# A change to a kernel

A Trainium2 kernel in raw Bass. Each change is traced through the code before it is run; then its result is given, and at the end why.

## The kernel

This version passes the check below. Parts that the changes do not touch are left out, as marked.

~~~python
import numpy as np
import concourse.bass as bass
import concourse.mybir as mybir
from concourse.alu_op_type import AluOpType as ALU
F32 = mybir.dt.float32
BF16 = mybir.dt.bfloat16
I32 = mybir.dt.int32
ACT = mybir.ActivationFunctionType
X = mybir.AxisListType.X
P = 128
B, L, D = 2, 1024, 128
T = B * L
NT = T // P
NTB = L // P
BLK = 512
NB = T // BLK
TPB = BLK // P
class Arena:
    def __init__(self, nc, words):
        self.t, self.words, self.top = nc.alloc_sbuf_tensor("arena", [P, words], F32), words, 0
    def reset(self):
        self.top = 0
    def take(self, shape, dtype=F32):
# ... lines 24 to 34 left out
class Count:
    def __init__(self, nc, name):
        self.sem, self.n = nc.alloc_semaphore(name), 0
    def on(self, instruction, by=1):
        instruction.then_inc(self.sem, by)
        self.n += by
        return self.n
class Core:
    def __init__(self, nc):
        self.nc, self.mem, self.named = nc, {}, {}
        self.pe, self.dve, self.act, self.pool, self.sp = nc.tensor, nc.vector, nc.scalar, nc.gpsimd, nc.sync
        self.own_dve, self.own_act, self.own_pool = (Count(nc, "own_" + n) for n in ("dve", "act", "pool"))
        self.loads = Count(nc, "loads")
        self.psum = nc.alloc_psum_tensor("psum", [P, 8, BLK], F32)
        self.turn = 0
# ... lines 50 to 60 left out
    def keep(self, name, shape, dtype=F32):
        self.mem[name] = self.nc.alloc_sbuf_tensor(name, shape, dtype)
    def sb(self, name, shape, dtype=F32):
        self.mem[name] = self.arena.take(shape, dtype)
        return self.mem[name]
    def load(self, name, source, shape, dtype=F32):
        self.loads.on(self.sp.dma_start(self.sb(name, shape, dtype)[:], source), 16)
# ... lines 68 to 70 left out
def norm_dve(c, x, eps, landed):
    dve, own, k = c.dve, c.own_dve, c.turn
    bn, mv, rs, xn = c.mem["bn"], c.mem["mv"], c.mem["rs"], c.mem["xn"]
# ... lines 74 to 87 left out
def norm_pe(c, banks):
    pe, ps, k, xn, ident = c.pe, c.psum, c.turn, c.mem["xn"], c.mem["ident"]
# ... lines 90 to 92 left out
            pe.wait_ge(c.sem("n_xnt"), NB * k + b - len(banks) + 1)
# ... lines 94 to 97 left out
    act, ps, k, rs = c.act, c.psum, c.turn, c.mem["rs"]
# ... lines 99 to 102 left out
        act.copy(out_at(b), ps[:, banks[b % len(banks)], :]).then_inc(c.sem("n_xnt"), 1)
# ... lines 104 to 109 left out
def logits_pe(c, name, weights):
    pe, ps, xnT, lt, S = c.pe, c.psum, c.mem["xnT"], c.mem["lt"], c.sem
    for b, bank in enumerate((0, 1, 3, 4)):
# ... lines 113 to 117 left out
        mm = pe.transpose(ps[:, 2, t * NE:(t + 1) * NE], lt[:, t // TPB, t % TPB * P:(t % TPB + 1) * P], c.mem["ident"][0:NE, 0:NE])
    mm.then_inc(S(name + "_lgt"), 1)
def logits_dve(c, name):
    for b, bank in enumerate((0, 1, 3, 4)):
        c.dve.wait_ge(c.sem(name + "_lg"), b + 1)
        c.dve.tensor_copy(c.mem["lt"][:, b, :], c.psum[0:NE, bank, :]).then_inc(c.sem(name + "_lt"), 1)
def route_pe(c, name, top):
    pe, ps, s, S = c.pe, c.psum, c.mem, c.sem
# ... lines 126 to 131 left out
    step = 2 * TPB
# ... lines 133 to 141 left out
def route_dve(c, name, bias, top):
    s, dve, own, ps, S = c.mem, c.dve, c.own_dve, c.psum, c.sem
# ... lines 144 to 147 left out
        dve.tensor_copy(s["values"][:, 0:2, k * NT:(k + 1) * NT], s["number"][:])
# ... lines 149 to 166 left out
    before, total = ps[:, 3, 0:NT * NE], ps[:, 4, 0:NT * NE]
# ... lines 168 to 180 left out
    step = 1
    while step <= NT:
        dve_step(c, dve.tensor_tensor(b[:, NT:2 * NT + 1, :], a[:, NT:2 * NT + 1, :],
                                      a[:, NT - step:2 * NT + 1 - step, :], ALU.add))
        a, b, step = b, a, 2 * step
    count = a[:, 2 * NT, :].unsqueeze(2).broadcast_to([P, NE, NT])
    more, tiles, begin, end, below = (s[n] for n in ("more", "tiles", "begin", "end", "below"))
    dve_step(c, dve.tensor_tensor(more[:], count, s["mult"][:].unsqueeze(1).broadcast_to([P, NE, NT]), ALU.is_gt))
# ... lines 189 to 206 left out
    n, TC, values = tiles_of(top), top * NT, s["values"]
    flat = lambda v: v.rearrange("p k t -> p (k t)")
    if top == 2:
        dve.wait_ge(S(name + "_gexp"), 1)
        g, rest = s["g"], s["rest"]
        part = lambda c0: values[:, c0, :].rearrange("p (k t) -> p k t", k=top)
# ... lines 213 to 221 left out
    step = 2 * TPB
# ... lines 223 to 231 left out
    after, owner, expert = s["after"], s["owner"], s["expert"]
# ... lines 233 to 263 left out
        self.t, self.pair, self.slot, self.turn = s - lag, (k - lag) % 2, (k - lag) % SLOTS, turn + (k - lag) // SLOTS
# ... lines 265 to 267 left out
def experts_pe(c, name, top, gated):
    pe, ps, m, S = c.pe, c.psum, c.mem, c.sem
    n, ident, wup, wdown = tiles_of(top), m["ident"], m["e_up"], m["e_down"]
# ... lines 271 to 281 left out
    def step(turn, k):
        x0, u, g, d = (Lag(turn, k, lag, n) for lag in range(4))
        if u.there:
            e = expert_of(c, pe, u.t)
            pe.wait_ge(copied, u.t + 1)
            pe.sem_inc(S("unread"), 1)
            pe.matmul(ps[:, u.pair, :], xt[:, u.pair, :], merged(wup[:, bass.ds(e, 1), 0:F]), start=True, stop=True).then_inc(up, 1)
        if not gated and x0.there:
            turn_x(turn, k)
        if d.there:
            ed = bass.ds(expert_of(c, pe, d.t), 1) if gated else slice(0, 1)
            pe.wait_ge(ready, d.t + 1)
            pe.wait_ge(hcopied, d.t + 1)
            pe.sem_inc(S("unread"), 1)
            for f in range(FC):
                mm = pe.matmul(ps[:, 5 + 2 * d.pair, 0:P], ht[:, f * P:(f + 1) * P], merged(wdown[:, ed, f * P:(f + 1) * P]),
                               start=f == 0, stop=f == FC - 1)
            mm.then_inc(down, 1)
        if g.there:
            pe.wait_ge(hidden, g.t + 1)
            for f in range(FC):
                mm = pe.transpose(ps[:, 4, f * P:(f + 1) * P], h[:, g.pair, f * P:(f + 1) * P], ident[:])
            mm.then_inc(hturned, 1)
        if gated and x0.there:
            turn_x(turn, k)
        if gated and u.there:
            pe.matmul(ps[:, 2 + u.pair, :], xt[:, u.pair, :], merged(wup[:, bass.ds(e, 1), F:2 * F]),
                      start=True, stop=True).then_inc(again, 1)
    steps(pe, n, step)
def experts_dve(c, name, top, gated):
    dve, ps, m, S = c.dve, c.psum, c.mem, c.sem
# ... lines 313 to 327 left out
    def step(turn, k):
        x0, u, g, d = (Lag(turn, k, lag, n) for lag in range(4))
        if not gated and u.there:
            e = expert_of(c, dve, u.t)
            dve.wait_ge(up, u.t + 1)
            dve.sem_inc(S("unread"), 1)
            dve.tensor_tensor(sg[:, u.pair, :], ps[:, u.pair, :], merged(m["e_bias"][:, bass.ds(e, 1), :]), ALU.add).then_inc(hidden, 1)
        if not gated and x0.there:
            turn_x(turn, k, x0)
        if d.there:
            if d.begun:
                dve.wait_ge(stored[d.slot], 16 * d.turn)
                dve.sem_inc(S("unread"), 1)
            dve.tensor_copy(m["e_to"][:, d.slot:d.slot + 1], m["target"][:, bass.ds(d.t, 1)]).then_inc(aimed, 1)
            dve.wait_ge(down, d.t + 1)
            yp = ps[:, 5 + 2 * d.pair, 0:P]
            if gated:
                dve.tensor_scalar(y[:, d.slot, :], yp, m["gate"][:, bass.ds(d.t, 1)], None, ALU.mult).then_inc(ready, 1)
            else:
                dve.tensor_copy(y[:, d.slot, :], yp).then_inc(ready, 1)
        if gated and x0.there:
            turn_x(turn, k, x0)
        if gated and u.there:
            dve.wait_ge(again, u.t + 1)
            dve.wait_ge(acted, u.t + 1)
            dve.tensor_tensor(h[:, u.pair, :], sg[:, u.pair, :], ps[:, 2 + u.pair, :], ALU.mult).then_inc(hidden, 1)
# ... lines 354 to 356 left out
def experts_act(c, name, top, gated):
    act, ps, m, S = c.act, c.psum, c.mem, c.sem
# ... lines 359 to 361 left out
    def step(turn, k):
        u, g = Lag(turn, k, 1, n), Lag(turn, k, 2, n)
        if u.there and gated:
            act.wait_ge(up, u.t + 1)
            act.activation(sg[:, u.pair, :], ps[:, u.pair, :], ACT.Silu).then_inc(acted, 1)
        if u.there and not gated:
            act.wait_ge(hidden, u.t + 1)
            act.activation(h[:, u.pair, :], sg[:, u.pair, :], ACT.Gelu).then_inc(acted, 1)
        if g.there:
            act.wait_ge(hturned, g.t + 1)
            act.copy(ht[:], ps[:, 4, :]).then_inc(hcopied, 1)
    steps(act, n, step)
def experts_pool(c, name, top, gated, src, dst):
    pool, m, S = c.pool, c.mem, c.sem
# ... lines 376 to 379 left out
    add = dict(compute_op=ALU.add) if gated else {}
# ... lines 381 to 386 left out
        pool.sem_inc(S("unread"), 1)
        index = bass.IndirectOffsetOnAxis(ap=m["e_from"][:, k:k + 1], axis=0)
        pool.indirect_dma_start(xs[:, k, :], None, src, index).then_inc(landed[k], 16)
    def scatter(turn, k, d):
# ... lines 391 to 394 left out
        pool.sem_inc(S("unread"), 1)
        pool.wait_ge(ready, d.t + 3)
        pool.sem_inc(S("unread"), 1)
        index = bass.IndirectOffsetOnAxis(ap=m["e_to"][:, d.slot:d.slot + 1], axis=0)
        pool.indirect_dma_start(dst, index, y[:, d.slot, :], None, **add).then_inc(stored[d.slot], 16)
    def step(turn, k):
        x0, d = Lag(turn, k, 0, n), Lag(turn, k, 3, n)
        if not gated and x0.there and x0.more:
            gather(x0.t + SLOTS, k)
        if d.there:
            scatter(turn, k, d)
        if gated and x0.there and x0.more:
            gather(x0.t + SLOTS, k)
# ... lines 408 to 410 left out
def results_sp(c, name, top, rows):
    for k in range(SLOTS):
        c.sp.wait_ge(c.sem(f"{name}_stored{k}"), 16 * (tiles_of(top) // SLOTS))
    for n in range(NB):
        at = slice(n * TPB, (n + 1) * TPB)
        c.sp.dma_start(c.mem["e_back"][:, at, :],
                       rows[n * BLK:(n + 1) * BLK].rearrange("(t p) d -> p t d", p=P)).then_inc(c.sem(f"{name}_back{n}"), 16)
def sorted_memory(c, w, top, up):
    n = tiles_of(top)
    for name, shape in (("lower", [P, NE * NE]), ("mult", [P, NT]), ("lanes", [P, P])):
# ... lines 421 to 426 left out
    for name, shape in (("lo", [P, NT, NE]), ("rank", [P, NT, NE]),
                        ("first", [P, NT, NE]), ("second", [P, NT, NE]), ("sel", [P, NT, NE]), ("pick", [P, NT, NE]),
                        ("l1", [P, NT]), ("l2", [P, NT]), ("g1", [P, NT]), ("g2", [P, NT]), ("ones", [P, P]),
                        ("scan0", [P, 2 * NT + 1, NE]), ("scan1", [P, 2 * NT + 1, NE]), ("more", [P, NE, NT]),
                        ("tiles", [P, NE]), ("begin", [P, NE]), ("end", [P, NE]), ("below", [P, NE, NE]),
                        ("row", [P, NT, NE]), ("pick2", [P, top, NT, NE]), ("rowf", [P, top, NT]),
# ... lines 433 to 439 left out
    for name, shape in (("cmp", [P, NT, NE, NE]), ("eq", [P, NT, NE, NE]), ("lower_b", [P, NE * NE]), ("at_lane", [P, top * NT, P]), ("at_tile", [P, top * NT, n]), ("carry", [P, top * NT, C, n]),
                        ("values", [P, C, top * NT]), ("lanes_b", [P, P]), ("tiles_b", [P, n]), ("lane_b", [P, top, NT]),
                        ("tile_b", [P, top, NT])):
        c.sb(name, shape, BF16)
    for name, shape in (("rest", [P, 2, top, NT]), ("found", [P, C, n])):
# ... lines 445 to 462 left out
def rows_out_sp(c, name, k):
    c.sp.wait_ge(c.sem("n_row"), NT * (c.turn + 1))
    c.sp.dma_start(c.rows_x[k].rearrange("(t p) d -> p t d", p=P), c.mem["xn"][:]).then_inc(c.sem(name + "_rows"), 16)
# ... lines 466 to 471 left out
def ffn0_dve(c, x):
    dve, own = c.dve, c.own_dve
    norm_dve(c, x, 1e-5, None)
    dve.wait_ge(c.loads.sem, c.loads.n)
# ... lines 476 to 478 left out
    for n in range(NB):
        dve.wait_ge(c.sem(f"f0_back{n}"), 16)
        xb = x[:, n * TPB:(n + 1) * TPB, :]
        own.on(dve.tensor_tensor(xb, xb, c.mem["e_back"][:, n * TPB:(n + 1) * TPB, :], ALU.add))
def ffn0_pe(c):
    norm_pe(c, (6, 7))
    c.pe.wait_ge(c.loads.sem, c.loads.n)
# ... lines 486 to 506 left out
def ffn1_sp(c, w, x, out):
    for name in ("up", "down", "bias"):
        source = w["f1_" + name]
        c.sp.dma_start(c.mem["e_" + name][:], source.partition_broadcast(P) if name == "bias" else source).then_inc(c.sem("f1_weights"), 16)
# ... lines 511 to 517 left out
def ffn1_dve(c, x):
    m, dve, own, S = c.mem, c.dve, c.own_dve, c.sem
    bc = lambda v, k: m[v][:].unsqueeze(1).broadcast_to([P, k, D])
    norm_dve(c, x, 1e-5, None)
    dve.wait_ge(c.loads.sem, c.loads.n)
# ... lines 523 to 543 left out
    for n in range(NB):
        at = slice(n * TPB, (n + 1) * TPB)
        dve.wait_ge(S("f1_scaled"), n + 1)
        dve_step(c, dve.tensor_tensor(back[:, at, :], back[:, at, :], bc("f1_gamma", TPB), ALU.mult))
        dve.tensor_tensor(x[:, at, :], x[:, at, :], back[:, at, :], ALU.add).then_inc(S("f1_done"), 1)
def ffn1_act(c):
    m, act, S = c.mem, c.act, c.sem
    y, back, rs, off = m["xn"], m["e_back"], m["rs"], m["f1_off"]
# ... lines 552 to 556 left out
    for t in range(NT):
        z = act.activation(back[:, t, :], y[:, t, :], ACT.Identity, scale=rs[:, t:t + 1], bias=off[:, t:t + 1])
        if t % TPB == TPB - 1:
            z.then_inc(S("f1_scaled"), 1)
def ffn1_pe(c):
    norm_pe(c, (6, 7))
    c.pe.wait_ge(c.loads.sem, c.loads.n)
    logits_pe(c, "f1", c.mem["f1_rw"][:])
    route_pe(c, "f1", 1)
    experts_pe(c, "f1", 1, False)
def ffn1(c, w, x, out):
    ffn1_sp(c, w, x, out)
    ffn1_dve(c, x)
    ffn1_pe(c)
    ffn1_act(c)
    experts_pool(c, "f1", 1, False, c.rows_x[1], c.rows_y[1])
def ffn1_layout(a, out):
    out["f1_rw"] = a["L1_ffn_Wr"].T
    out["f1_up"] = a["L1_ffn_W1"].transpose(1, 0, 2)
    out["f1_bias"] = a["L1_ffn_b1"]
    out["f1_down"] = a["L1_ffn_Wo"].reshape(FC, P, D).transpose(1, 0, 2).reshape(P, 1, F)
    out["f1_bo"], out["f1_gamma"], out["f1_beta"] = a["L1_ffn_bo"], a["L1_ffn_gamma"], a["L1_ffn_beta"]
# ... lines 579 to 589 stand in the diff
    c.load("a1_bcol", w["a1_bcol"], [D, 4])
    c.load("a1_bv", w["a1_bv"].partition_broadcast(P), [P, D])
# ... lines 592 to 734 stand in the diff
                                 m["a1_sin"][:, lpos:lpos + BLK], ALU.add, ALU.mult).then_inc(S("a1_tt"), 1)
        dve.wait_ge(S("a1_tt"), n + 1)
# ... lines 737 to 783 stand in the diff
            sums[:, :, :, 0:HD], m["a1_rd"][:, k].unsqueeze(3).broadcast_to([P, NTB, HG, HD]),
            ALU.mult).then_inc(S("a1_at"), 1)
    dve.wait_ge(S("a1_biased"), 1)
# ... lines 787 to 920 stand in the diff
    attn1_act(c)
    attn1_dve(c, x)
    attn1_pool(c, x)
def attn1_layout(a, out):
    swap = np.arange(D).reshape(-1, 2)[:, ::-1].reshape(-1)
    for n in ("q", "k"):
        out[f"a1_w{n}"] = a[f"L1_attn_W{n}"].T
        out[f"a1_w{n}s"] = a[f"L1_attn_W{n}"][swap].T
    out["a1_wv"] = a["L1_attn_Wv"].T
    out["a1_wo"] = a["L1_attn_Wo"].T
    bq, bk = a["L1_attn_bq"], a["L1_attn_bk"]
    out["a1_bcol"] = np.stack([bq, bq[swap], bk, bk[swap]], 1)
    out["a1_bv"], out["a1_bo"] = a["L1_attn_bv"], a["L1_attn_bo"]
    f = np.float32
    inv = (f(1.0) / f(10000.0) ** (np.arange(0, HD, 2, dtype=f) / f(HD))).astype(f)
    ang = np.repeat(np.arange(L, dtype=f)[:, None] * inv[None, :], 2, axis=1).T
    sign = np.where(np.arange(HD) % 2 == 0, f(-1), f(1))[:, None]
    out["a1_cos"] = np.tile(np.cos(ang), (NH, 1)).astype(f)
    out["a1_sin"] = np.tile(np.sin(ang) * sign, (NH, 1)).astype(f)
H0, DK = 4, 32
CH = 32
NCH = L // CH
# ... lines 943 to 948 left out
BS, BU, BO = (slice(k * CH, (k + 1) * CH) for k in range(3))
FIRS = ((1, 0, 1), (2, 1, 2), (3, 3, 8))
UNITS = ((5,), (1, 2), (3, 0))
HEADS = [slice(32 * h, 32 * h + 32) for h in range(H0)]
def attn0_memory(c, w):
    for n, shape in (("w3", [D, 3, D]), ("bw", [D, D]), ("w1x", [D, D]), ("w1s", [P, D]), ("w2", [D, 24]),
                     ("b1", [D, 1]), ("tapc", [D, 2, 4]), ("ow", [D, D]), ("onorm", [D, 1]), ("fw1", [D, 1]), ("fw", [P, 44]),
# ... lines 956 to 1010 left out
def attn0_sp(c, scr_a, scr_t):
    sp, m, S = c.sp, c.mem, c.sem
# ... lines 1013 to 1015 left out
    for j in range(4):
        for g in range(H0):
            sp.dma_start(v4[32 * j:32 * j + 32, g, :, PAD + j:PAD + L],
                         br[32 * g:32 * g + 32, 5, :].rearrange("p (b t) -> p b t", b=B)[:, :, 0:L - j]).then_inc(S("a0_v4"), 16)
# ... lines 1020 to 1032 left out
def attn0_pool(c):
    pool, m, S = c.pool, c.mem, c.sem
    v4, kk, op, br, tmp = m["v4"], m["kk"], m["op"], m["br"], m["tmp"]
    pool.memset(op[:, NCH], 0.0).then_inc(S("a0_opz"), 1)
    pool.wait_ge(c.loads.sem, c.loads.n)
# ... lines 1038 to 1040 left out
    for b in range(B):
        pool.tensor_copy(op[:, 0:NCH, b, QT, :],
                         kk[:, 0, b * L:(b + 1) * L].rearrange("p (n i) -> p n i", i=CH)).then_inc(S("a0_qtok"), 1)
# ... lines 1044 to 1057 left out
def attn0_dve(c, x):
    dve, own, ps, m, S = c.dve, c.own_dve, c.psum, c.mem, c.sem
    bt, tt, op, br, kk, am, xnd, asub = (m[n] for n in ("bt", "tt", "op", "br", "kk", "am", "xnd", "asub"))
    z2, csum, sbuf, st, uh = (m[n] for n in ("z2", "csum", "sbuf", "st", "uh"))
# ... lines 1062 to 1067 left out
    dve.wait_ge(c.loads.sem, c.loads.n)
    dve.tensor_tensor(m["a0_wf"][:], m["a0_w3"][:, 0, :].unsqueeze(1).broadcast_to([D, 4, D]),
                      m["taps"], ALU.mult).then_inc(S("a0_wf"), 1)
    for n in range(NB):
# ... lines 1072 to 1075 left out
        for j in range(4):
            for s in range(2):
                tap, src, dst = m["a0_tapc"][:, s, j:j + 1], z2[:, s, b, t0 + j:t0 + j + BLK], csum[:, n % 2, s, :]
                if j == 0:
                    dve.tensor_scalar(dst, src, tap, None, ALU.mult).then_inc(S("a0_conv"), 1)
                else:
                    dve.wait_ge(S("a0_conv"), 8 * n + 2 * j + s - 1)
                    dve.scalar_tensor_tensor(dst, src, tap, dst, ALU.mult, ALU.add).then_inc(S("a0_conv"), 1)
    dve.wait_ge(S("a0_conv_out"), NB)
    dve_step(c, dve.tensor_scalar(bt[:], bt[:], 0.5, 0.5, ALU.mult, ALU.add))
    dve.tensor_tensor(m["a0_wfir"][:], m["a0_fw"][:].unsqueeze(2).broadcast_to([P, 44, 32]),
                      m["a0_diag"][:].unsqueeze(1).broadcast_to([P, 44, 32]), ALU.mult).then_inc(S("a0_wfir"), 1)
    own.on(dve.tensor_tensor(xnd, br[:, 5, :], bt[:], ALU.mult))
    for n in range(2 * NB):
        s, sl = key_query(n)
        dve.wait_ge(S("a0_rn"), n + 1)
        dve.tensor_tensor(kk[:, s, sl], kk[:, s, sl], ps[:, n, :], ALU.mult).then_inc(S("a0_qk"), 1)
# ... lines 1093 to 1097 left out
    for b in range(B):
        for g in range(GR):
# ... lines 1100 to 1104 left out
            dve.tensor_tensor(op[:, 4 * g:4 * g + 4, b, AT, :], prods[:, :, 0, :],
                              m["a0_incl"][:].unsqueeze(1).broadcast_to([P, 4, CH]), ALU.mult).then_inc(S("a0_am"), 1)
# ... lines 1107 to 1146 left out
    raw, stt, sqb, fu, part, tmp, lo, mh, wexp = (m[n] for n in ("raw", "stt", "sqb", "fu", "part", "tmp", "a0_lo", "a0_m", "wexp"))
# ... lines 1148 to 1182 left out
    for n in range(NB):
        sl, t = block_sl(n), tmp[:, n % 2]
        for s in range(S6):
            k = n * S6 + s
            dve.wait_ge(S("a0_wt"), k + 1)
            to = fu[:, sl] if s == 0 else t[:, s - 1, :]
# ... lines 1189 to 1205 left out
    for n in range(NB):
        dve.wait_ge(S("a0_out"), n + 1)
        xb = x[:, n * TPB:(n + 1) * TPB, :]
        own.on(dve.tensor_tensor(xb, xb, ps[:, n, :].rearrange("p (t d) -> p t d", d=D), ALU.add))
def attn0_act(c):
    act, own, ps, m, S = c.act, c.own_act, c.psum, c.mem, c.sem
    xp, z2, csum, kk, bt, br, sq, kbuf, ab = (m[n] for n in ("xp", "z2", "csum", "kk", "bt", "br", "sq", "kbuf", "ab"))
    norm_act(c, (6, 7), lambda b: xp[:, b // 2, 3 + b % 2 * BLK:3 + b % 2 * BLK + BLK])
    act.wait_ge(c.loads.sem, c.loads.n)
    for n in range(NB):
        b, t0, sl, base = n // 2, n % 2 * BLK, block_sl(n), 4 * (n % 2)
# ... lines 1217 to 1255 left out
        for i, (s, _, _) in enumerate(FIRS):
# ... lines 1257 to 1273 left out
    act.activation(g0, g0, ACT.Ln, bias=1.0).then_inc(S("a0_softplus"), 1)
# ... lines 1275 to 1287 left out
            act.sem_inc(S("unread"), 1)
# ... lines 1289 to 1333 left out
def attn0_pe(c):
    pe, ps, m, S = c.pe, c.psum, c.mem, c.sem
    xp, kk, br, sq, ab, kbuf, v4 = (m[n] for n in ("xp", "kk", "br", "sq", "ab", "kbuf", "v4"))
# ... lines 1337 to 1340 left out
    for n in range(NB):
        b, t0, base = n // 2, n % 2 * BLK, 4 * (n % 2)
# ... lines 1343 to 1379 left out
        for i, (_, g0, ng) in enumerate(FIRS):
# ... lines 1381 to 1392 left out
    sbuf, st, uh, op = m["sbuf"], m["st"], m["uh"], m["op"]
# ... lines 1394 to 1396 left out
            pe.sem_inc(S("unread"), 1)
# ... lines 1398 to 1421 left out
            pe.sem_inc(S("unread"), 1)
            for b in range(B):
                pe.wait_ge(S("a0_sc"), n * B + b + 1)
                pe.sem_inc(S("unread"), 1)
# ... lines 1426 to 1432 left out
                pe.sem_inc(S("unread"), 1)
# ... lines 1434 to 1441 left out
                pe.sem_inc(S("unread"), 1)
# ... lines 1443 to 1547 left out
    for n, shape in (("x", [P, NT, D]), ("xn", [P, NT, D]), ("xnT", [P, T + 8]), ("bn", [P, NT, 6]),
                     ("mv", [P, NT, 2]), ("rs", [P, NT]), ("ident", [P, P]), ("zero", [P, D])):
        c.keep(n, shape)
    c.sp.dma_start(c.mem["ident"][:], w["ident"]).then_inc(c.sem("ident"), 16)
# ... lines 1552 to 1566 left out
    c.pe.wait_ge(c.sem("ident"), 16)
# ... lines 1568 to 1571 left out
    c.turn = 1
# ... lines 1573 to 1577 left out
    c.turn = 2
# ... lines 1579 to 1583 left out
    c.turn = 3
# ... lines 1585 to 1598 left out
~~~

## The check

Each version is built for the chip and then run in the instruction-level simulator with its race detector on. The run must end, and the outputs must be finite and agree with the reference within bounds. A version can fail by a data race, a semaphore race, a deadlock, NaN or inf, wrong values, a read of memory that it has not written, or a refusal by the build. The simulator fills memory that was never written with NaN and refuses most reads of bytes that still belong to an earlier tile.

## Change 1, to the kernel above

~~~diff
--- before.py
+++ after.py
@@ -579,11 +579,17 @@
 NH, HD = 16, 8
 NG = 4
 HG = NH // NG
-KR = 9 * HD
+PAIRS = 7
+KR = PAIRS * HD
 KA = KR + 3
+S1B = 64
 QH = L // BLK
 U = 2 * NTB
 G = B * NG
+TILES = 2 * U * G
+AHEAD = 26
+UNITS1 = ((1, 0), (1, 1), (0, 0), (0, 1), (1, 2), (1, 3), (0, 2), (0, 3))
+FAST = 4
 def attn1_memory(c, w):
     for n in ("wq", "wqs", "wk", "wks", "wv", "wo"):
         c.load("a1_" + n, w["a1_" + n], [D, D])
@@ -592,143 +598,150 @@
     c.load("a1_bo", w["a1_bo"].partition_broadcast(P), [P, D])
     c.load("a1_cos", w["a1_cos"], [D, L])
     c.load("a1_sin", w["a1_sin"], [D, L])
-    c.sb("a1_t", [P, 2, 2, BLK])
-    c.sb("a1_part", [P, 2, 3, BLK], BF16)
+    c.sb("a1_part", [P, 4, 3, BLK], BF16)
     c.sb("a1_v", [P, NT, D])
     c.sb("a1_q", [P, NG, HG, L], BF16)
     c.sb("a1_k", [P, NG, HG, L], BF16)
     c.sb("a1_va", [P, NTB, NH, 32])
     c.sb("a1_p", [P, 2 * HG, BLK])
     c.sb("a1_o", [P, B * NG * QH, BLK])
+    c.mem["a1_t"] = c.mem["a1_o"][:, 8:16, :].rearrange("p (n k) t -> p n k t", k=2)
     c.sb("a1_mx", [P, 2, HG * 4])
-    c.sb("a1_mr", [P, HG * 4])
+    c.sb("a1_mn", [P, 2, HG * 4])
     c.sb("a1_ms", [P, 3, 32], BF16)
     c.sb("a1_mt", [P, 3, 32], BF16)
     c.sb("a1_rd", [P, 2, NTB, HG])
-def prime_order(project, project_v, max_tile, max_rows):
-    for b in range(QH):
-        project(2 * b)
-        project(2 * b + 1)
-        project_v(b)
-    project(4)
-    project(5)
-    project_v(2)
-    project(6)
-    for t in range(32):
-        if t == 4:
-            project(7)
-        if t == 8:
-            project_v(3)
-        max_tile(t)
-        if t % 16 == 15:
-            max_rows(t // 16)
-def nothing(*_):
-    return None
+def tile_at(n):
+    return n // 32, n % 32 // 16, n % 16 // 4, n % 4
+def banks_of(n):
+    return ((0, 1), (2, 7))[n % 2]
+def tiles_before(u):
+    return [n for n in (2 * u + AHEAD, 2 * u + AHEAD + 1) if n < TILES]
 def attn1_pe(c):
     pe, ps, m, S = c.pe, c.psum, c.mem, c.sem
     xnT, q, kk, va, pt, o = m["xnT"], m["a1_q"], m["a1_k"], m["a1_va"], m["a1_p"], m["a1_o"]
     norm_pe(c, (4, 5))
     pe.wait_ge(c.loads.sem, c.loads.n)
-    pe.sem_inc(S("a1_pv"), U + 2)
     def project(n):
-        b, what = divmod(n, 2)
+        what, b = UNITS1[n]
         pe.wait_ge(S("n_xnt"), NB * c.turn + b + 1)
         if n >= 2:
             pe.wait_ge(S("a1_tt"), n - 1)
-        if b >= 1:
-            pe.wait_ge(S("a1_v"), b)
         xs = xnT[:, b * BLK:(b + 1) * BLK]
         w1, w2 = (("a1_wq", "a1_wqs"), ("a1_wk", "a1_wks"))[what]
-        bank1, bank2 = ((0, 1), (2, 7))[what]
+        bank1, bank2 = banks_of(n)
         pe.matmul(ps[:, bank1, :], m[w1][:], xs, start=True, stop=True)
         pe.matmul(ps[:, bank2, :], m[w2][:], xs, start=True, stop=True).then_inc(S("a1_proj"), 1)
     def project_v(b):
-        pe.wait_ge(S("a1_tt"), 2 * b + 1)
+        pe.wait_ge(S("n_xnt"), NB * c.turn + NB)
         for j in range(TPB):
-            mm = pe.matmul(ps[:, 0, j * D:(j + 1) * D], xnT[:, (b * TPB + j) * P:(b * TPB + j + 1) * P],
+            mm = pe.matmul(ps[:, 3 + b, j * D:(j + 1) * D], xnT[:, (b * TPB + j) * P:(b * TPB + j + 1) * P],
                            m["a1_wv"][:], start=True, stop=True)
         mm.then_inc(S("a1_vp"), 1)
-    def max_tile(st, k, t):
-        qh, h, qt = t // 16, (t % 16) // 4, t % 4
-        bank = 3 + 2 * (t % 2)
-        pe.wait_ge(S("a1_red"), st * 32 + t + 1)
-        for half in range(2):
-            mm = pe.matmul(ps[:, bank + half, :], q[0:KR, k, h, (qh * 4 + qt) * P:(qh * 4 + qt + 1) * P],
-                           kk[0:KR, k, h, half * BLK:(half + 1) * BLK], start=True, stop=True)
-        mm.then_inc(S("a1_s1"), 1)
-    def first_tile(t):
-        if t == 0:
-            pe.wait_ge(S("a1_ones_v"), 1)
-            pe.wait_ge(S("a1_load0"), 32)
-        max_tile(0, 0, t)
-    prime_order(project, project_v, first_tile, nothing)
-    pe.wait_ge(S("a1_v"), NB)
-    pe.wait_ge(S("a1_tt"), 2 * NB)
-    def step(st, k, i, kn):
-        pe.wait_ge(S("a1_va"), st + 1)
-        pe.wait_ge(S(f"a1_load{kn}"), 32 * (i + (2 if kn == 0 else 1)))
-        for u in range(U + 1):
-            qh, kb = divmod(u, NTB)
-            if u < U:
-                if kb == 0:
-                    pe.wait_ge(S(f"a1_mrow{qh}"), 16 * (st + 2))
-                for h in range(HG):
-                    n = u * HG + h
-                    pe.wait_ge(S("a1_exp"), st * (U * HG) + (n + 2 if n else n + 4))
-                    pe.matmul(ps[:, n % 3, :], kk[0:KA, k, h, kb * P:(kb + 1) * P],
-                              q[0:KA, k, h, qh * BLK:(qh + 1) * BLK], start=True, stop=True).then_inc(S("a1_s2"), 1)
-                    if h % 2 == 1:
-                        max_tile(st + 1, kn, 2 * u + h // 2)
-            if u >= 1:
-                uu = u - 1
-                qh1, kb1 = divmod(uu, NTB)
-                pe.wait_ge(S("a1_exp"), st * (U * HG) + (uu * HG + HG + 4))
-                if kb1 == 0:
-                    pe.wait_ge(S("a1_o"), st * QH + qh1 + 1)
-                for h in range(HG):
-                    mm = pe.matmul(ps[32 * h:32 * h + 32, 7, :], va[:, kb1, k * HG + h, :],
-                                   pt[:, (uu % 2) * HG + h, :], start=kb1 == 0, stop=kb1 == NTB - 1,
-                                   skip_group_check=True)
-                mm.then_inc(S("a1_pv"), 1)
-    with pe.Fori(0, B) as i:
-        for k in range(NG):
-            step(i * NG + k, k, i, (k + 1) % NG)
-    pe.wait_ge(S("a1_o"), G * QH + 1)
-    pe.wait_ge(S("a1_red"), (G + 1) * 32 + 2)
-    pe.wait_ge(S("a1_exp"), G * U * HG + 4)
-    for n in range(G):
+    def max_half(n, half):
+        g, qh, h, qt = tile_at(n)
+        k, bank = g % NG, 3 + 2 * (n % 2)
+        if half == 0:
+            if n == 0:
+                pe.wait_ge(S("a1_v"), NB)
+                pe.wait_ge(S("a1_first"), 3 * 16)
+            if n == 16:
+                pe.wait_ge(S("a1_second"), 16)
+            if n >= 32 and n % 32 == 0:
+                pe.wait_ge(S(f"a1_one{g}"), 2 * 16)
+            if n >= 2:
+                pe.wait_ge(S("a1_red"), n - 1)
+        rows = slice(S1B, S1B + KR)
+        mm = pe.matmul(ps[:, bank + half, :], q[rows, k, h, (qh * 4 + qt) * P:(qh * 4 + qt + 1) * P],
+                       kk[rows, k, h, half * BLK:(half + 1) * BLK], start=True, stop=True)
+        if half == 1:
+            mm.then_inc(S("a1_s1"), 1)
+    def scores(u, h):
+        st, qh, kb = u // U, u % U // NTB, u % NTB
+        k, n = st % NG, u * HG + h
+        if h == 0 and u % U == 0:
+            pe.wait_ge(S(f"a1_two{st}"), 2 * 16)
+        if h == 0 and kb == 0:
+            pe.wait_ge(S(f"a1_mrow{qh}"), 16 * (st + 1))
+        if n >= 3:
+            pe.wait_ge(S("a1_exp"), n - 2)
+        pe.matmul(ps[:, n % 3, :], kk[0:KA, k, h, kb * P:(kb + 1) * P],
+                  q[0:KA, k, h, qh * BLK:(qh + 1) * BLK], start=True, stop=True).then_inc(S("a1_s2"), 1)
+    def values(u):
+        st, qh, kb = u // U, u % U // NTB, u % NTB
+        if kb == 0:
+            pe.wait_ge(S("a1_va"), min(st + 1, NG) if st < NG else st + 1)
+            if u >= NTB:
+                pe.wait_ge(S("a1_o"), u // NTB)
+        pe.wait_ge(S("a1_exp"), u * HG + HG)
+        for h in range(HG):
+            mm = pe.matmul(ps[32 * h:32 * h + 32, 7, :], va[:, kb, (st % NG) * HG + h, :],
+                           pt[:, (u % 2) * HG + h, :], start=kb == 0, stop=kb == NTB - 1, skip_group_check=True)
+        mm.then_inc(S("a1_pv"), 1)
+    def out_turned(n):
         k = n % 2
         if n >= 2:
             pe.wait_ge(S("a1_at"), n - 1)
+        pe.wait_ge(S("a1_red"), TILES)
+        pe.wait_ge(S("a1_o"), QH * (n + 1))
         for j in range(NTB):
-            mm = pe.transpose(ps[:, 2 * k + j // TPB, j % TPB * P:(j % TPB + 1) * P],
+            mm = pe.transpose(ps[:, 3 + 2 * k + j // TPB, j % TPB * P:(j % TPB + 1) * P],
                               o[:, n * QH + j // TPB, j % TPB * P:(j % TPB + 1) * P], m["ident"][:])
         mm.then_inc(S("a1_ot"), 1)
+    project(0)
+    project(1)
+    for b in range(NB):
+        project_v(b)
+    project(2)
+    project(3)
+    project(4)
+    project(5)
+    for n in range(AHEAD):
+        max_half(n, 0)
+        max_half(n, 1)
+        if n == 8:
+            project(6)
+        if n == 12:
+            project(7)
+    pe.wait_ge(S("a1_tt"), 8)
+    for u in range(G * U):
+        beside = tiles_before(u)
+        for i, n in enumerate(beside or (None, None)):
+            scores(u, 2 * i)
+            if n is not None:
+                max_half(n, 0)
+            scores(u, 2 * i + 1)
+            if n is not None:
+                max_half(n, 1)
+            if i == 0 and u:
+                values(u - 1)
+        if not beside and u >= G * U - G + 1:
+            out_turned(u - (G * U - G + 1))
+    values(G * U - 1)
+    out_turned(G - 1)
     for b in range(NB):
         pe.wait_ge(S("a1_at"), (b // QH + 1) * NG)
         for j in range(TPB):
-            mm = pe.transpose(ps[:, 4 + b, j * P:(j + 1) * P], m["xn"][:, b * TPB + j, :], m["ident"][:])
+            mm = pe.transpose(ps[:, b % 3, j * P:(j + 1) * P], m["xn"][:, b * TPB + j, :], m["ident"][:])
         mm.then_inc(S("a1_att"), 1)
-    pe.wait_ge(S("a1_at"), G)
+        if b == 2:
+            pe.wait_ge(S("a1_ct"), 1)
     for b in range(NB):
         pe.wait_ge(S("a1_ct"), b + 1)
         for j in range(TPB):
-            mm = pe.matmul(ps[:, b, j * D:(j + 1) * D], xnT[:, (b * TPB + j) * P:(b * TPB + j + 1) * P],
+            mm = pe.matmul(ps[:, 3 + b, j * D:(j + 1) * D], xnT[:, (b * TPB + j) * P:(b * TPB + j + 1) * P],
                            m["a1_wo"][:], start=True, stop=True)
         mm.then_inc(S("a1_out"), 1)
 def attn1_dve(c, x):
     dve, own, ps, m, S = c.dve, c.own_dve, c.psum, c.mem, c.sem
-    v, mx, mr, msp, mt = m["a1_v"], m["a1_mx"], m["a1_mr"], m["a1_ms"], m["a1_mt"]
+    v, mx, msp, mt, part = m["a1_v"], m["a1_mx"], m["a1_ms"], m["a1_mt"], m["a1_part"]
     norm_dve(c, x, 1e-5, None)
     dve.wait_ge(c.loads.sem, c.loads.n)
-    dve.sem_inc(S("a1_red"), 2)
     def project(n):
-        b, what = divmod(n, 2)
-        lpos, b1, t = (b * BLK) % L, 2 * what, m["a1_t"][:, what]
-        bank1, bank2 = ((0, 1), (2, 7))[what]
+        what, b = UNITS1[n]
+        lpos, b1, t = (b * BLK) % L, 2 * what, m["a1_t"][:, n]
+        bank1, bank2 = banks_of(n)
         dve.wait_ge(S("a1_proj"), n + 1)
-        if n >= 2:
-            dve.wait_ge(S("a1_r2"), n - 1)
         own.on(dve.scalar_tensor_tensor(t[:, 0, :], ps[:, bank1, :], m["a1_bcol"][:, b1:b1 + 1],
                                         m["a1_cos"][:, lpos:lpos + BLK], ALU.add, ALU.mult))
         dve.scalar_tensor_tensor(t[:, 1, :], ps[:, bank2, :], m["a1_bcol"][:, b1 + 1:b1 + 2],
@@ -737,47 +750,43 @@
         dve.tensor_tensor(t[:, 0, :], t[:, 0, :], t[:, 1, :], ALU.add).then_inc(S("a1_r0"), 1)
     def project_v(b):
         dve.wait_ge(S("a1_vp"), b + 1)
-        dve.tensor_tensor(v[:, b * TPB:(b + 1) * TPB, :], ps[:, 0, :].rearrange("p (t d) -> p t d", d=D),
+        dve.tensor_tensor(v[:, b * TPB:(b + 1) * TPB, :], ps[:, 3 + b, :].rearrange("p (t d) -> p t d", d=D),
                           m["a1_bv"][:].unsqueeze(1).broadcast_to([P, TPB, D]), ALU.add).then_inc(S("a1_v"), 1)
-    def max_tile(st, t):
-        qh, h, qt = t // 16, (t % 16) // 4, t % 4
-        bank = 3 + 2 * (t % 2)
-        dve.wait_ge(S("a1_s1"), st * 32 + t + 1)
+    def max_tile(n):
+        g, qh, h, qt = tile_at(n)
+        bank, e = 3 + 2 * (n % 2), 2 * g + qh
+        if n % 16 == 0 and e >= 2:
+            dve.wait_ge(S("a1_mn"), e - 1)
+        dve.wait_ge(S("a1_s1"), n + 1)
         dve.tensor_reduce(mx[:, qh, h * 4 + qt:h * 4 + qt + 1],
                           ps[:, bank:bank + 2, :].rearrange("p a b -> p (a b)"), X, ALU.max).then_inc(S("a1_red"), 1)
-    def max_rows(st, qh):
-        e = st * 2 + qh
-        n = HG * 4
-        dve.wait_ge(S("a1_red"), st * 32 + 16 * qh + 18)
-        dve.tensor_scalar(msp[:, 0, 0:n], mx[:, qh, :], -1.0, None, ALU.mult).then_inc(S("a1_chain"), 1)
-        dve.wait_ge(S("a1_chain"), e * 4 + 1)
-        dve.scalar_tensor_tensor(mr[:], mx[:, qh, :], -1.0, msp[:, 0, 0:n], ALU.mult, ALU.subtract).then_inc(S("a1_chain"), 1)
-        dve.wait_ge(S("a1_chain"), e * 4 + 2)
-        dve.tensor_copy(msp[:, 1, 0:n], mr[:]).then_inc(S("a1_chain"), 1)
-        dve.wait_ge(S("a1_chain"), e * 4 + 3)
-        dve.tensor_tensor(msp[:, 2, 0:n], mr[:], msp[:, 1, 0:n], ALU.subtract).then_inc(S("a1_chain"), 1)
-        dve.wait_ge(S("a1_chain"), e * 4 + 4)
-        dve.wait_ge(S("a1_ms"), 64 * (e + 1))
+    def max_rows(e):
+        dve.wait_ge(S("a1_split"), e + 1)
+        if e:
+            dve.wait_ge(S("a1_ms"), 64 * e)
         dve.transpose(mt[:].rearrange("p a b -> p (a b)"), msp[:].rearrange("p a b -> p (a b)")).then_inc(S("a1_mc"), 1)
-    def first_tile(t):
-        if t == 0:
-            dve.wait_ge(S("a1_idle"), 1)
-        max_tile(0, t)
-    prime_order(project, project_v, first_tile, lambda qh: max_rows(0, qh))
-    with dve.Fori(0, B) as i:
-        for k in range(NG):
-            st = i * NG + k
-            for u in range(U):
-                if u == NTB:
-                    max_rows(st + 1, 0)
-                for half in range(2):
-                    max_tile(st + 1, 2 * u + half)
-            max_rows(st + 1, 1)
-    dve.wait_ge(S("a1_red"), (G + 1) * 32 + 2)
+    project(0)
+    project(1)
+    project_v(0)
+    project_v(1)
+    project(2)
+    t, p2 = m["a1_t"][:, 2], part[:, 2]
+    dve.wait_ge(S("a1_h0"), 3)
+    dve.tensor_tensor(t[:, 1, :], t[:, 0, :], p2[:, 0, :], ALU.subtract).then_inc(S("a1_r1q"), 1)
+    project_v(2)
+    dve.wait_ge(S("a1_h1"), 3)
+    dve.tensor_tensor(p2[:, 2, :], t[:, 1, :], p2[:, 1, :], ALU.subtract).then_inc(S("a1_r2q"), 1)
+    project(3)
+    project_v(3)
+    for n in range(TILES):
+        max_tile(n)
+        if n >= 19 and (n - 19) % 16 == 0:
+            max_rows((n - 19) // 16)
+    max_rows(2 * G - 1)
     for n in range(G):
         b, g, k = n // NG, n % NG, n % 2
         dve.wait_ge(S("a1_ot"), n + 1)
-        sums = ps[:, 2 * k:2 * k + 2, :].rearrange("p a b -> p (a b)").rearrange("p (t h d) -> p t h d", t=NTB, d=32)
+        sums = ps[:, 3 + 2 * k:5 + 2 * k, :].rearrange("p a b -> p (a b)").rearrange("p (t h d) -> p t h d", t=NTB, d=32)
         dve_step(c, dve.reciprocal(m["a1_rd"][:, k], sums[:, :, :, HD]))
         dve.tensor_tensor(
             m["xn"][:, b * NTB:(b + 1) * NTB, g * 32:(g + 1) * 32].rearrange("p t (h d) -> p t h d", d=HD),
@@ -787,134 +796,210 @@
     for b in range(NB):
         dve.wait_ge(S("a1_out"), b + 1)
         xb = x[:, b * TPB:(b + 1) * TPB, :]
-        own.on(dve.tensor_tensor(xb, xb, ps[:, b, :].rearrange("p (t d) -> p t d", d=D), ALU.add))
+        own.on(dve.tensor_tensor(xb, xb, ps[:, 3 + b, :].rearrange("p (t d) -> p t d", d=D), ALU.add))
 def attn1_act(c):
     act, ps, m, S = c.act, c.psum, c.mem, c.sem
     pt, o = m["a1_p"], m["a1_o"]
     norm_act(c, (4, 5), xnt_block(c))
     act.wait_ge(c.loads.sem, c.loads.n)
-    act.sem_inc(S("a1_exp"), 4)
-    act.sem_inc(S("a1_o"), 1)
-    def project(n):
-        b, what = divmod(n, 2)
-        t, part = m["a1_t"][:, what], m["a1_part"][:, what]
+    def leading(n):
+        if n >= 4:
+            act.wait_ge(S(f"a1_st{n - 4}"), 48)
         act.wait_ge(S("a1_r0"), n + 1)
-        if n >= 2:
-            act.wait_ge(S(f"a1_st{2 * ((b - 1) // 2) + what}"), 48 * ((b - 1) % 2 + 1))
-        act.copy(part[:, 0, :], t[:, 0, :]).then_inc(S("a1_h0"), 1)
-        act.wait_ge(S("a1_r1"), n + 1)
-        act.copy(part[:, 1, :], t[:, 1, :]).then_inc(S("a1_h1"), 1)
-    prime_order(project, nothing, nothing, nothing)
-    with act.Fori(0, B) as i:
-        for k in range(NG):
-            st = i * NG + k
-            for u in range(U + 1):
-                if u < U:
-                    for h in range(HG):
-                        n = u * HG + h
-                        act.wait_ge(S("a1_s2"), st * (U * HG) + n + 1)
-                        if h == 0:
-                            act.wait_ge(S("a1_pv"), st * U + u + U + 1)
-                        act.activation(pt[:, (u % 2) * HG + h, :], ps[:, n % 3, :], ACT.Exp,
-                                       scale=float(HD) ** -0.5).then_inc(S("a1_exp"), 1)
-                uu = u - 1
-                if u >= 1 and uu % NTB == NTB - 1:
-                    act.wait_ge(S("a1_pv"), st * U + uu + U + 3)
-                    act.sem_inc(S("unread"), 1)
-                    act.copy(o[:, bass.ds(i * (NG * QH) + (k * QH + uu // NTB), 1), :].rearrange("p o q -> p (o q)"),
-                             ps[:, 7, :]).then_inc(S("a1_o"), 1)
+        act.copy(m["a1_part"][:, n % 4, 0, :], m["a1_t"][:, n % 4, 0, :]).then_inc(S("a1_h0"), 1)
+    def following(n):
+        if n == 2:
+            act.wait_ge(S("a1_r1q"), 1)
+        else:
+            act.wait_ge(S("a1_r1"), n + 1 if n < 2 else n)
+        act.copy(m["a1_part"][:, n % 4, 1, :], m["a1_t"][:, n % 4, 1, :]).then_inc(S("a1_h1"), 1)
+    def biased(n):
+        what, b = UNITS1[n]
+        act.wait_ge(S("a1_proj"), n + 1)
+        act.wait_ge(S("a1_r2"), n - 4 + 1 if n < 6 else n - 4)
+        if n == 6:
+            act.wait_ge(S("a1_r2q"), 1)
+        for k, bank in enumerate(banks_of(n)):
+            z = act.activation(m["a1_t"][:, n % 4, k, :], ps[:, bank, :], ACT.Identity,
+                               bias=m["a1_bcol"][:, 2 * what + k:2 * what + k + 1])
+        z.then_inc(S("a1_tt"), 1)
+    leading(0)
+    leading(1)
+    following(0)
+    leading(2)
+    following(1)
+    following(2)
+    leading(3)
+    following(3)
+    biased(4)
+    biased(5)
+    leading(4)
+    following(4)
+    biased(6)
+    leading(5)
+    following(5)
+    biased(7)
+    leading(6)
+    following(6)
+    leading(7)
+    following(7)
+    for u in range(G * U):
+        for h in range(HG):
+            n = u * HG + h
+            act.wait_ge(S("a1_s2"), n + 1)
+            if h == 0 and u >= 2:
+                act.wait_ge(S("a1_pv"), u - 1)
+            act.activation(pt[:, (u % 2) * HG + h, :], ps[:, n % 3, :], ACT.Exp, scale=float(HD) ** -0.5).then_inc(S("a1_exp"), 1)
+        if u and u % NTB == 0:
+            act.wait_ge(S("a1_pv"), u)
+            act.copy(o[:, u // NTB - 1, :], ps[:, 7, :]).then_inc(S("a1_o"), 1)
+    act.wait_ge(S("a1_pv"), G * U)
+    act.copy(o[:, G * QH - 1, :], ps[:, 7, :]).then_inc(S("a1_o"), 1)
     for b in range(NB):
         act.wait_ge(S("a1_att"), b + 1)
-        act.copy(m["xnT"][:, b * BLK:(b + 1) * BLK], ps[:, 4 + b, :]).then_inc(S("a1_ct"), 1)
+        act.copy(m["xnT"][:, b * BLK:(b + 1) * BLK], ps[:, b % 3, :]).then_inc(S("a1_ct"), 1)
+def pool_step(c, instruction):
+    c.own_pool.on(instruction)
+    c.pool.wait_ge(c.own_pool.sem, c.own_pool.n)
 def attn1_pool(c, x):
     pool, own, m, S = c.pool, c.own_pool, c.mem, c.sem
-    va, v = m["a1_va"], m["a1_v"]
-    pool.wait_ge(c.loads.sem, c.loads.n)
-    own.on(pool.memset(va[:], 0.0))
-    pool.wait_ge(own.sem, own.n)
-    pool.memset(va[:, :, :, HD:HD + 1], 1.0).then_inc(S("a1_ones_v"), 1)
+    va, v, mx, mn, msp = m["a1_va"], m["a1_v"], m["a1_mx"], m["a1_mn"], m["a1_ms"]
     two = float(np.frombuffer(np.array([0x3F803F80], np.uint32).tobytes(), np.float32)[0])
-    kwords = m["a1_k"][64:96].rearrange("p g h t -> p (g h t)").bitcast(F32)
-    pool.wait_ge(S("a1_ones_v"), 1)
+    kwords = m["a1_k"][32:64].rearrange("p g h t -> p (g h t)").bitcast(F32)
     pool.memset(kwords, two).then_inc(S("a1_ones_k"), 1)
     pool.wait_ge(S("a1_ones_k"), 1)
-    pool.memset(m["a1_ms"][:], 0.0).then_inc(S("a1_idle"), 1)
-    def project(n):
-        what = n % 2
-        t, part = m["a1_t"][:, what], m["a1_part"][:, what]
+    pool_step(c, pool.memset(va[:], 0.0))
+    pool_step(c, pool.memset(va[:, :, :, HD:HD + 1], 1.0))
+    pool_step(c, pool.memset(msp[:], 0.0))
+    pool.wait_ge(c.loads.sem, c.loads.n)
+    def subtract(n):
+        k = n if n < 2 else n - 1
+        t, part = m["a1_t"][:, n % 4], m["a1_part"][:, n % 4]
         pool.wait_ge(S("a1_h0"), n + 1)
         pool.tensor_tensor(t[:, 1, :], t[:, 0, :], part[:, 0, :], ALU.subtract).then_inc(S("a1_r1"), 1)
+        pool.wait_ge(S("a1_r1"), k + 1)
         pool.wait_ge(S("a1_h1"), n + 1)
         pool.tensor_tensor(part[:, 2, :], t[:, 1, :], part[:, 1, :], ALU.subtract).then_inc(S("a1_r2"), 1)
-    prime_order(project, nothing, nothing, nothing)
+        pool.wait_ge(S("a1_r2"), k + 1)
+    def rotate(n):
+        what, b = UNITS1[n]
+        lpos, t = (b * BLK) % L, m["a1_t"][:, n % 4]
+        pool.wait_ge(S("a1_tt"), n + 1)
+        pool_step(c, pool.tensor_tensor(t[:, 0, :], t[:, 0, :], m["a1_cos"][:, lpos:lpos + BLK], ALU.mult))
+        pool_step(c, pool.tensor_tensor(t[:, 1, :], t[:, 1, :], m["a1_sin"][:, lpos:lpos + BLK], ALU.mult))
+        pool.tensor_tensor(t[:, 0, :], t[:, 0, :], t[:, 1, :], ALU.add).then_inc(S("a1_r0"), 1)
+        pool.wait_ge(S("a1_r0"), n + 1)
+        subtract(n)
+    def values(st):
+        k, b = st % NG, st // NG
+        if st >= NG:
+            pool.wait_ge(S("a1_pv"), (st - NG + 1) * U)
+        pool.tensor_copy(va[:, :, k * HG:(k + 1) * HG, 0:HD],
+                         v[:, b * NTB:(b + 1) * NTB, k * HG * HD:(k + 1) * HG * HD].rearrange("p t (h d) -> p t h d", d=HD)).then_inc(S("a1_va"), 1)
+        pool.wait_ge(S("a1_va"), st + 1)
+    def split_rows(e):
+        k = e % 2
+        pool.wait_ge(S("a1_red"), 16 * (e + 1))
+        pool.tensor_scalar(mn[:, 0], mx[:, k, :], -1.0, None, ALU.mult).then_inc(S("a1_mn"), 1)
+        pool.wait_ge(S("a1_mn"), e + 1)
+        if e:
+            pool.wait_ge(S("a1_mc"), e)
+        pool_step(c, pool.tensor_copy(msp[:, 0, 0:16], mn[:, 0]))
+        pool_step(c, pool.tensor_tensor(mn[:, 1], mn[:, 0], msp[:, 0, 0:16], ALU.subtract))
+        pool_step(c, pool.tensor_copy(msp[:, 1, 0:16], mn[:, 1]))
+        pool.tensor_tensor(msp[:, 2, 0:16], mn[:, 1], msp[:, 1, 0:16], ALU.subtract).then_inc(S("a1_split"), 1)
+        pool.wait_ge(S("a1_split"), e + 1)
+    subtract(0)
+    subtract(1)
+    subtract(3)
     pool.wait_ge(S("a1_v"), NB)
+    for st in range(NG):
+        values(st)
+    rotate(4)
+    rotate(5)
+    rotate(6)
+    split_rows(0)
+    rotate(7)
+    split_rows(1)
+    split_rows(2)
     pool.tensor_tensor(x[:], x[:], m["a1_bo"][:].unsqueeze(1).broadcast_to([P, NT, D]), ALU.add).then_inc(S("a1_biased"), 1)
-    with pool.Fori(0, B) as i:
-        for k in range(NG):
-            st = i * NG + k
-            pool.wait_ge(S("a1_pv"), st * U + U + 1)
-            pool.tensor_copy(
-                va[:, :, k * HG:(k + 1) * HG, 0:HD],
-                v[:, bass.ds(i * NTB, NTB), k * HG * HD:(k + 1) * HG * HD].rearrange("p t (h d) -> p t h d", d=HD)).then_inc(S("a1_va"), 1)
+    pool.wait_ge(S("a1_biased"), 1)
+    for e in range(3, 2 * G):
+        split_rows(e)
+        if e >= 6 and e % 2 == 0 and e // 2 + 1 < G:
+            values(e // 2 + 1)
 def attn1_sp(c):
     nc, sp, m, S = c.nc, c.sp, c.mem, c.sem
     q, kk, mt = m["a1_q"], m["a1_k"], m["a1_mt"]
-    scr_q = nc.dram_tensor("scr_q", [NH, HD, 9, T], BF16, kind="Internal").ap()
-    scr_k = nc.dram_tensor("scr_k", [NH, HD, 9, T], BF16, kind="Internal").ap()
+    scr = [nc.dram_tensor(f"scr_{n}", [NH, HD, PAIRS, T], BF16, kind="Internal").ap() for n in "qk"]
     scr_m = nc.dram_tensor("scr_m", [2, 3, HG * 4, 4, 32], BF16, kind="Internal").ap()
-    sp.sem_inc(S("a1_ms"), 64)
+    def store(n):
+        what, b = UNITS1[n]
+        to = scr[what].rearrange("h d r t -> (h d) r t")[:, :, b * BLK:(b + 1) * BLK]
+        for third in range(3):
+            if third < 2:
+                sp.wait_ge(S(("a1_h0", "a1_h1")[third]), n + 1)
+            elif n == 2:
+                sp.wait_ge(S("a1_r2q"), 1)
+            else:
+                sp.wait_ge(S("a1_r2"), n + 1 if n < 2 else n)
+            rows = to[:, 3 * third:min(3 * third + 3, PAIRS), :] if what == 0 else to[:, third:PAIRS:3, :]
+            sp.dma_start(rows, m["a1_part"][:, n % 4, third, :].unsqueeze(1).broadcast_to([P, rows.shape[1], BLK])).then_inc(S(f"a1_st{n}"), 16)
+    def load(what, base, k, at, to, sem):
+        sp.dma_start((q, kk)[what][base:base + KR, k, :, to],
+                     scr[what][k * HG:(k + 1) * HG, :, :, at].rearrange("h d r t -> (d r) h t")).then_inc(S(sem), 16)
+    def group(base, g, name):
+        k, b = g % NG, g // NG
+        for what in (1, 0):
+            load(what, base, k, slice(b * L, (b + 1) * L), slice(0, L), name)
+    def max_rows(e):
+        g, qh = e // 2, e % 2
+        sp.wait_ge(S("a1_mc"), e + 1)
+        for r in range(4):
+            sp.dma_start(scr_m[qh, :, :, r, :].rearrange("a i j -> i a j"), mt[32 * r:32 * r + 16]).then_inc(S("a1_ms"), 16)
+        sp.wait_ge(S("a1_ms"), 64 * (e + 1))
+        if g >= 1:
+            sp.wait_ge(S("a1_s2"), 1)
+        sp.dma_start(q[KR:KA, g % NG, :, qh * BLK:(qh + 1) * BLK],
+                     scr_m[qh].rearrange("a (h t) r j -> a h (t r j)", h=HG)).then_inc(S(f"a1_mrow{qh}"), 16)
+    block = [slice(b * BLK, (b + 1) * BLK) for b in range(QH)]
+    store(0)
+    store(1)
+    sp.wait_ge(S("a1_ones_k"), 1)
+    sp.wait_ge(S("a1_st0"), 48)
+    load(1, S1B, 0, block[0], block[0], "a1_first")
+    store(2)
+    sp.wait_ge(S("a1_st1"), 48)
+    load(1, S1B, 0, block[1], block[1], "a1_first")
+    sp.wait_ge(S("a1_st2"), 48)
+    load(0, S1B, 0, block[0], block[0], "a1_first")
+    store(3)
+    sp.wait_ge(S("a1_st3"), 48)
+    load(0, S1B, 0, block[1], block[1], "a1_second")
+    for g in range(NG):
+        group(0, g, f"a1_two{g}")
+        if g + 1 < NG:
+            group(S1B, g + 1, f"a1_one{g + 1}")
+        if g == 1:
+            max_rows(0)
+    for n in range(4, 6):
+        store(n)
+    max_rows(1)
+    for n in range(6, 8):
+        store(n)
+    for n in range(4, 8):
+        sp.wait_ge(S(f"a1_st{n}"), 48)
+    max_rows(2)
+    for e in range(3, 2 * G):
+        max_rows(e)
+        if e % 2 == 1 and e // 2 + 3 < G:
+            g = e // 2 + 3
+            sp.wait_ge(S("a1_s1"), 32 * (g - NG + 1))
+            group(S1B, g, f"a1_one{g}")
+            sp.wait_ge(S("a1_pv"), U * (g - NG + 1))
+            group(0, g, f"a1_two{g}")
     for qh in range(2):
-        sp.sem_inc(S(f"a1_mrow{qh}"), 16)
-    def project(n):
-        b, what = divmod(n, 2)
-        part, scr = m["a1_part"][:, what], (scr_q, scr_k)[what]
-        for third in range(3):
-            to = scr.rearrange("h d r t -> (h d) r t")[:, :, b * BLK:(b + 1) * BLK]
-            to = to[:, 3 * third:3 * third + 3, :] if what == 0 else to[:, bass.ds(third, 3, 3), :]
-            sp.wait_ge(S(("a1_h0", "a1_h1", "a1_r2")[third]), n + 1)
-            sp.dma_start(to, part[:, third, :].unsqueeze(1).broadcast_to([P, 3, BLK])).then_inc(S(f"a1_st{2 * (b // 2) + what}"), 16)
-    def load(bsel, k):
-        for dst, scr in ((q, scr_q), (kk, scr_k)):
-            src = scr[k * HG:(k + 1) * HG].rearrange("h d r (b t) -> b (d r) h t", b=B)[bsel]
-            if not isinstance(bsel, int):
-                src = src.rearrange("o r h t -> (o r) h t")
-            sp.dma_start(dst[0:KR, k, :, :], src).then_inc(S(f"a1_load{k}"), 16)
-    def max_rows(st, k, qh):
-        e, n = st * 2 + qh, HG * 4
-        sp.wait_ge(S("a1_mc"), e + 1)
-        sp.wait_ge(S(f"a1_mrow{qh}"), 16 * (st + 1))
-        for r in range(4):
-            sp.dma_start(scr_m[qh, :, :, r, :].rearrange("a i j -> i a j"), mt[32 * r:32 * r + n]).then_inc(S("a1_ms"), 16)
-        sp.wait_ge(S("a1_ms"), 64 * (e + 2))
-        sp.dma_start(q[KR:KA, k, :, qh * BLK:(qh + 1) * BLK],
-                     scr_m[qh].rearrange("a (h t) r j -> a h (t r j)", h=HG)).then_inc(S(f"a1_mrow{qh}"), 16)
-    for b in range(QH):
-        project(2 * b)
-        project(2 * b + 1)
-    sp.wait_ge(S("a1_st0"), 96)
-    sp.wait_ge(S("a1_st1"), 96)
-    sp.wait_ge(S("a1_ones_k"), 1)
-    load(0, 0)
-    load(0, 1)
-    project(4)
-    project(5)
-    project(6)
-    project(7)
-    max_rows(0, 0, 0)
-    max_rows(0, 0, 1)
-    sp.wait_ge(S("a1_st2"), 96)
-    sp.wait_ge(S("a1_st3"), 96)
-    with sp.Fori(0, B) as i:
-        for k in range(NG):
-            st = i * NG + k
-            sp.wait_ge(S("a1_pv"), st * U + 2)
-            load(bass.ds(i, 1) if k < 2 else bass.ds(i * -1 + 1, 1), (k + 2) % NG)
-            max_rows(st + 1, (k + 1) % NG, 0)
-            max_rows(st + 1, (k + 1) % NG, 1)
-    for k in range(NG):
-        sp.wait_ge(S(f"a1_load{k}"), 96 if k < 2 else 64)
-    for qh in range(2):
-        sp.wait_ge(S(f"a1_mrow{qh}"), 16 * (G + 2))
+        sp.wait_ge(S(f"a1_mrow{qh}"), 16 * G)
 def attn1(c, w, x):
     attn1_sp(c)
     attn1_pe(c)
~~~

### Trace

1. The diff in order.
- Constants: `PAIRS = 7`, so `KR` is 56 and `KA` is 59; `S1B = 64`, `TILES = 256`, `AHEAD = 26`, `UNITS1`; `FAST` is unused.
- Memory: `a1_t` becomes a view of `a1_o[:, 8:16]`, `a1_part` has four slots, `a1_mn` replaces `a1_mr`.
- PE: `Fori` unrolled; max tiles at rows 64:120 into banks 3 to 6, scores at rows 0:59 into banks 0 to 2, values in bank 7, `project_v` in 3 to 6, final transposes in `b % 3`, output in `3 + b`.
- DVE: units 0 to 3, tile maxima, the transpose.
- ACT: `leading`, `following`, `biased` for units 4 to 7, then exp.
- Pool: memsets ahead of the loads wait, `subtract`, `rotate`, `values`, `split_rows`.
- SP: `store`, `load`, `group`, `max_rows` with new semaphores; the `mrow` wait before the `scr_m` writes is gone.

2. Pairing. Query stores put thirds in rows 0:3, 3:6, 6:7. Key stores use `third:PAIRS:3`: rows 0,3,6; 1,4; 2,5. All seven rows of each are written. The products are q0k0, q0k1, q0k2, q1k0, q1k1, q1k2, q2k0. What is dropped is of order 2^-24. The broadcast counts 3,3,1 and 3,2,2 come from `rows.shape[1]`. Closed.

3. Rows and first writers. `kwords` is `a1_k[32:64]`, all ones; SP waits `a1_ones_k` before any load, and loads at base 0 overwrite rows 0:56, leaving 56:59 as ones. Query rows 56:59 come from `max_rows`. Rows 64:120 come from `load(..., S1B, ...)`. Tile 0 waits `a1_first` 48: key blocks 0 and 1 and query block 0. Tile 16 waits `a1_second`. Nothing unwritten is read. K=56 at partition 64 and K=59 at 0 are legal starts.

4. Row tiles. Scores (row 0) and max tiles (row 64) may run together. The Trainium skill's PSUM page says two different row tiles may not write one bank × quadrant at once. Banks 0 to 2 against 3 to 6: disjoint. Values use 7.

5. Do the shared counters mix engines? `a1_tt`: DVE gives 1 to 4, ACT 5 to 8. ACT runs `leading(3)`, waiting `a1_r0` 4, before `biased(4)`; DVE's fourth `a1_tt` precedes that. `a1_r0`: DVE 1 to 4, Pool 5 to 8 after `a1_tt` 5. `a1_r1` and `a1_r2` are Pool only, order 0,1,3,4..7, so unit 3 is count 3; `following(3)` waits 3 and `store(3)` waits 3. Unit 2 uses `a1_r1q` and `a1_r2q`. Consistent.

6. Slot reuse. `biased(4)` waits `a1_r2` 1, `biased(5)` 2, `biased(6)` 2 plus `a1_r2q`, `biased(7)` 3: each means the old `a1_t` slot is read out. `leading(4)` waits `a1_st0` 48, all three stores. Pool's write of `part[..., 2]` waits `a1_h1`, after that. The ACT pair increments only on the second activation; the ACT queue is strict FIFO, and `z.then_inc` covers both reads.

7. Alias with `a1_o`. Index 8 is first written at u = 72, behind `a1_pv` 72. PE got there through `a1_mrow1`, SP's `a1_mc` 2 and Pool's `split_rows(1)`, issued after `rotate(7)`. The last use of `a1_t` is ordered earlier.

8. Startup deadlock? `split_rows(0)` sits behind `rotate(6)`, which needs `biased(6)`, `a1_proj` 7, issued after tile 8. Tile 8 needs only `a1_red` 7. `leading(5)`, `leading(6)`, `leading(7)` need stores 1, 2, 3, issued before SP blocks on `max_rows(0)`. `max_rows(0)` on DVE follows tile 19, inside the 26 primed. No cycle.

9. Steady state. Row batch e is needed at u = 8e and transposed after tile 16e+19, issued at u = 8e-4. For e = 1: tile 35 at u = 4, needed at 8. For e = 15: tile 259 does not exist; `max_rows(2 * G - 1)` stands after the loop, tile 255 at u = 114, needed at 120. Tile 32 waits `a1_one1`, issued in SP's first trip. DVE tile 32 waits `a1_mn` 1, tile 48 waits 2: `split_rows(e-2)` has read `mx`.

10. `scr_m` reuse without the old wait: can the four writes of batch e overtake the load of batch e-2? SP waits `a1_mc` e+1, which needs tile 16e+19, issued at u = 8e-4. PE waited at u = 8e-16 for `a1_mrow` of batch e-2. For e = 2: tile 51 at u = 12, `a1_mrow0` 16 awaited at u = 0. For e = 15 tile 255 at u = 114 is after u = 104. Ordered. `a1_ms` at 64(e+1) covers the writes before the load back, and DVE's wait on 64e frees `mt`.

11. Group reload, g = 4 after e = 3: `a1_s1` 32 frees rows 64:120 of slot 0, `a1_pv` 16 frees rows 0:59. Stores 4 to 7 were awaited. `a1_one4` is needed at tile 128, u = 51; for g = 7 the load `a1_two7` waits `a1_pv` 64, needed at u = 112. Query rows 56:59 of g = 4 are written by e = 8, after that wait. `a1_va`: Pool's `values(4)` waits `a1_pv` 16 after `split_rows(6)`, needed at u = 64; `values(7)` waits 64, needed at 112.

12. PSUM rings. Score n waits exp n-2, freeing bank n%3. Max tile n waits `a1_red` n-1. Bank 7 at u = 8 waits `a1_o` 1; ACT copies after `a1_pv` 8, which PE gives at u = 8. Probability slots wait `a1_pv` u-1. The first score waits `a1_tt` 8, so banks 0, 1, 2 and 7 are free.

13. Tail. `out_turned(0..6)` at u = 121..127 and the last after `values(127)`; each waits `a1_red` 256 and `a1_o` 2(n+1). Final transposes 0,1,2,0: the fourth follows `a1_ct` 1. Output banks 3 to 6 follow `a1_at` 8, awaited at b = 2. Bank 6 is then reused by the next `norm_pe(c, (6, 7))`, whose input is the `xn` that DVE makes after the additions reading bank 6.

14. Pool's memsets now precede `pool.wait_ge(c.loads.sem, c.loads.n)`. Could `a1_k` or `a1_va` overlay arena bytes of the previous stage still in use, such as `e_back`? Whatever fences stages is in left-out lines between `c.turn = 1` and `c.turn = 2`. The printed lines show no conflict, but do not close it either.

15. Engines and space. Pool touches SBUF only; mixed bf16/fp32 inputs stood on Pool before. `a1_part` grows 6 KiB, `a1_t` frees 8 KiB. `one`, `two`, `st` and others add about 18 semaphores; the total lies in left-out lines.

16. Forecast: every traced order and count closes. The riskiest new access is the unguarded `scr_m` rewrite, closed by `sp.wait_ge(S("a1_mc"), e + 1)` through PE's `a1_mrow` wait. The remaining doubts are Pool's early memsets and the semaphore total. A pass is expected.

Verdict before the run: it passes the check (chance of passing: 77 in 100).

### Result

The version passed the check.

## Why change 1 passed

A near version deadlocked:

~~~text
DeadlockException: Deadlock detected!
simulate(): machine quiescent with 6 timeline(s) still parked — deadlock:
  The program has branches, so an instruction said to be still to come may never run.
  Core 0: PL is stuck at I-8205 (TensorScalarPtr, kernel.py:903): a1_red (Sem116) is 32 and must be >= 48. Everything found on this core that adds to it has run; DVE I-8048 (TensorReduce, kernel.py:761) is the last in program order.
  Core 0: DVE is stuck at I-8050 (EventSemaphore, just before kernel.py:767): a1_split (Sem128) is 2 and must be >= 16. PL I-8214 (TensorTensor, kernel.py:910) would add 1, but comes 5 instructions after I-8205, where PL is stuck; 13 more instructions would add to it.
[cut]
~~~

From that version to this one:

~~~diff
--- before.py
+++ after.py
@@ -587,5 +587,5 @@
 U = 2 * NTB
 G = B * NG
-TILES = 2 * U
+TILES = 2 * U * G
 AHEAD = 26
 UNITS1 = ((1, 0), (1, 1), (0, 0), (0, 1), (1, 2), (1, 3), (0, 2), (0, 3))
~~~

The pass depends on PE, DVE and Pool agreeing on how many maximum tiles exist. `TILES = 2 * U * G` gives 2 × 16 × 8 = 256. That equals sixteen row batches of sixteen tiles, and Pool's last `pool.wait_ge(S("a1_red"), 16 * (e + 1))`, at e = 15, asks for exactly 256. PE's `tiles_before` issues the last tile, 255, at u = 114. DVE's `for n in range(TILES)` reduces it, and `max_rows(2 * G - 1)` then finds sixteen splits.

The near version's only difference is `TILES = 2 * U`, which is 32. DVE stops after 32 reductions, having run only `max_rows(0)` (tile 19; tile 35 is missing). It then enters `max_rows(15)`, which waits `a1_split` >= 16. Pool completes `split_rows(0)` and `split_rows(1)`, and `split_rows(2)` waits `a1_red` >= 48.

The message names both waits: `a1_red` is 32 and must be 48, `a1_split` is 2 and must be 16. I-8214 and 13 more would make the missing 14. The message also says that everything found that adds to `a1_red` has run, so this is a shortage of increments. The rule comes from the code and the message: a producer loop, together with whatever else adds to the semaphore, must supply every count its consumers wait for.

The trace in hindsight. The forecast was right. Step 9 decided it: it followed "tile 255 at u = 114" and placed `max_rows(2 * G - 1)` after the loop. Step 13 supports it with the wait on `a1_red` 256. Recounted, tile 16e+19 falls at u = 8e-4, and step 15's net of 18 semaphores holds: 25 new names less 7 dropped. Step 14 (stage fences) and the totals in step 15 rested on left-out lines. The pass settles, for the checker, that the early Pool memsets raised no race and that the semaphores and space fit. It says nothing of the chip.

To carry over. When unrolled loops on several engines take their trip count from one shared constant, multiply it out and compare it with the largest semaphore value any consumer waits for, including a call placed after the loop.
